# A change to a kernel

A Trainium2 kernel in Tile. Each change is traced through the code before it is run; then its result is given, and at the end why.

## The kernel

This version passes the check below. Parts that the changes do not touch are left out, as marked.

~~~python
from contextlib import ExitStack
import numpy as np
import concourse.bacc as bacc
import concourse.bass as bass
import concourse.tile as tile
from concourse import mybir
from concourse.bass_utils import run_bass_kernel_spmd
F32 = mybir.dt.float32
I32 = mybir.dt.int32
U8 = mybir.dt.uint8
AF = mybir.ActivationFunctionType
ALU = mybir.AluOpType
AX = mybir.AxisListType
P = 128
D = 256
S = 32
NB = P // S
J = 257
JK = J + S
H = 16
DH = 64
HD = H * DH
HS = D // H
# ... lines 24 to 29 stand in the diff
BIG = 3.0e38
FAR = 1.0e6
C_ID = 0
C_ONE = C_ID + P
C_TRI = C_ONE + P
C_PAIR = C_TRI + P
# ... lines 36 to 39 left out
C_COS = C_CAUS + S
C_SIN = C_COS + LAT
C_SLOT = C_SIN + LAT
C_END = C_SLOT + E
def constants():
# ... lines 45 to 49 left out
    for a in range(2):
        at = C_PAIR + a * 32
# ... lines 52 to 64 left out
def done(steps):
    for _ in steps:
        pass
class Kernel:
    def __init__(self, ctx, tc, a, out):
        self.ctx, self.tc, self.nc, self.a, self.out = ctx, tc, tc.nc, a, out
        self.nt = out.shape[0] // P
        self.nb = self.nt * NB
        self.const = ctx.enter_context(tc.tile_pool(name="const", bufs=1))
        self.psA = ctx.enter_context(tc.tile_pool(name="psA", bufs=3, space=bass.MemoryType.PSUM))
        self.psT = ctx.enter_context(tc.tile_pool(name="psT", bufs=2, space=bass.MemoryType.PSUM))
        self.psY = ctx.enter_context(tc.tile_pool(name="psY", bufs=3, space=bass.MemoryType.PSUM))
        self.psB = self.psY
        self.small = ctx.enter_context(tc.tile_pool(name="small", bufs=4))
    def bank(self, pool, name):
        return pool.tile([P, 512], F32, name=name, tag="bank")
    def load(self, pool, name, shape, src):
        t = pool.tile(shape, F32, name=name)
        self.nc.sync.dma_start(t, src)
        return t
    def row(self, pool, name, src, n):
        return self.load(pool, name, [P, n], src.partition_broadcast(P))
# ... lines 87 to 102 left out
    def layernorm(self, out, x):
        p, n = x.shape[0], x.shape[1]
        mv, rs = self.stats(x, n)
        for i in range(n):
            self.nc.vector.tensor_scalar(
                out[:, i, :], x[:, i, :], mv[:p, i, 0:1], rs[:p, i : i + 1], ALU.subtract, ALU.mult
            )
    def transposed(self, out, x):
        nc = self.nc
        ps = self.bank(self.psT, "psT")
        for k in range(2):
            nc.tensor.transpose(ps[:, k * P : (k + 1) * P], x[:, k * P : (k + 1) * P], self.ident)
        nc.any.tensor_copy(out, ps[:, : 2 * P].rearrange("p (a b) -> p a b", a=2))
    def normed(self, t):
# ... lines 117 to 119 left out
        zT = self.wk.tile([P, 2, P], F32, name="zT")
# ... lines 121 to 123 left out
    def product(self, ps, lhs, rhs):
        n = len(lhs)
        for i in range(n):
            self.nc.tensor.matmul(ps, lhsT=lhs[i], rhs=rhs[i], start=(i == 0), stop=(i == n - 1))
    def add_to_x(self, t, ps, bias=None):
# ... lines 129 to 167 left out
    def keyed(self, sim, sizes, tail=None):
        nc = self.nc
        at = self.atp.tile([P, len(sizes) - (tail is not None), 512], F32, name="at")
        at = [at[:, j, :] for j in range(at.shape[1])]
# ... lines 172 to 174 left out
        for j, n in enumerate(sizes):
            ps = self.bank(self.psT, "psT")
            for g in range(4):
                nc.tensor.transpose(ps[:n, g * P : (g + 1) * P], sim[:, g, k0 : k0 + n], self.ident)
            nc.any.tensor_copy(at[j][:n, :], ps[:n, :])
            k0 += n
        return at if tail is not None else [at[j][:n, :] for j, n in enumerate(sizes)]
    def weighed(self, yT, b, at, values):
        for kc in range(2):
            ps = self.bank(self.psY, "psY")
            self.product(ps, [v[:, kc * P : (kc + 1) * P] for v in values], at)
            self.nc.any.tensor_copy(
                yT[:, kc, :, b * S : (b + 1) * S], ps.rearrange("p (h i) -> p h i", h=H)
# ... lines 188 to 194 stand in the diff
                for odd in range(2):
                    h = 2 * (4 * half + p) + odd
                    self.product(
                        ps[DH * odd : DH * odd + DH, p * P : (p + 1) * P],
                        [wv[:, k, h * DH : (h + 1) * DH] for k in range(2)],
                        [yT[:, k, h, :] for k in range(2)],
                    )
            nc.any.tensor_copy(
                oT[:, 4 * half : 4 * half + 4, :].rearrange("p a b -> p (a b)"), ps
            )
        yield
        ps = self.bank(self.psY, "psY")
        self.product(ps[:, :D], [oT[:, p, :] for p in range(8)], [wo[:, p, :] for p in range(8)])
# ... lines 208 to 218 left out
    def attend_self(self, t, e, recip, v, wo, bias):
# ... lines 220 to 230 left out
        ps = self.bank(self.psY, "psY")
# ... lines 232 to 247 left out
        oT = self.wk.tile([P, 2, P], F32, name="oTs")
        self.transposed(oT, o.rearrange("p a b -> p (a b)"))
        yield
        ps = self.bank(self.psY, "psY")
        self.product(ps[:, :D], [oT[:, k, :] for k in range(2)], [wo[:, k, :] for k in range(2)])
        self.add_to_x(t, ps[:, :D], bias)
    def run(self):
        tc, nc, a = self.tc, self.nc, self.a
        c = self.load(self.const, "c", [P, C_END], a["consts"])
        self.ident = c[:, C_ID:C_ONE]
# ... lines 258 to 260 left out
        self.spread = c[:, C_SPREAD:C_B8]
# ... lines 262 to 266 left out
        self.slot = c[:, C_SLOT:C_END]
        nc.scalar.preload_act_table_set("natural_log_exp_and_others")
        self.mhalf = self.const.tile([P, 1], F32, name="mhalf")
        nc.vector.memset(self.mhalf, -0.5)
        self.x = self.const.tile([P, self.nt, D], F32, name="x")
        for t in range(self.nt):
            nc.sync.dma_start(self.x[:, t, :], a["x"][t * P : (t + 1) * P, :])
# ... lines 274 to 394 stand in the diff
        yield from self.self_first(t, sw, swo, sg)
        yield from self.route(t, gw)
    def self_first(self, t, sw, swo, sg):
        nc = self.nc
        _, zT = yield from self.normed(t)
        qk = self.wk.tile([P, 2 * H, HS], F32, name="qk1", bufs=1)
        ps = self.bank(self.psA, "psA")
        self.product(ps, [zT[:, k, :] for k in range(2)], [sw[:, k, : 2 * D] for k in range(2)])
        v3 = ps.rearrange("p (h d) -> p h d", d=HS)
        sq = self.wk.tile([P, 2 * H, HS], F32, name="sq1", bufs=1)
        nc.scalar.activation(sq, v3, AF.Square)
        ss = self.small.tile([P, 2 * H], F32, name="ss1")
        nc.vector.tensor_reduce(ss, sq, AX.X, ALU.add)
        self.rsqrt(ss, ss, 1.0 / HS, float(np.finfo(np.float32).eps))
# ... lines 409 to 412 left out
        ps = self.bank(self.psA, "psA")
# ... lines 414 to 418 left out
        ps = self.bank(self.psT, "psT")
# ... lines 420 to 423 left out
        qT = self.wk.tile([P, 2, P], F32, name="qT1")
# ... lines 425 to 437 left out
        ps = self.bank(self.psB, "psB")
        for b in range(NB):
            for k in range(2):
                nc.tensor.matmul(
                    ps[b * S : (b + 1) * S, k * D : (k + 1) * D],
                    lhsT=qT[:, k, b * S : (b + 1) * S],
# ... lines 444 to 446 left out
                )
        e = self.wk.tile([P, H, S], F32, name="e", bufs=self.eb)
        nc.any.tensor_copy(e.rearrange("p a b -> p (a b)"), ps)
        recip = self.softmax_heads(e)
        yield
        yield from self.attend_self(t, e, recip, v, swo, None)
# ... lines 453 to 458 stand in the diff
            [zT[:, k, :] for k in range(2)],
            [gw[:, k, :] for k in range(2)],
        )
        sgt = self.sgate[:, t : t + 1]
        nc.scalar.activation(sgt, ps[:, E : E + 1], AF.Exp, scale=-1.0)
        nc.vector.tensor_scalar(sgt, sgt, 1.0, None, ALU.add)
# ... lines 465 to 467 left out
        nc.vector.tensor_reduce(mx, ps[:, :E], AX.X, ALU.max, negate=True)
        pr = self.wk.tile([P, E], F32, name="pr")
        nc.scalar.activation(pr, ps[:, :E], AF.Exp, bias=mx, accum_out=sm)
        nc.vector.reciprocal(sm, sm)
        nc.vector.tensor_scalar(pr, pr, sm, None, ALU.mult)
# ... lines 473 to 482 left out
        ps = self.bank(self.psA, "psA")
# ... lines 484 to 498 left out
        far = self.small.tile([P, TOPK], F32, name="far")
        nc.vector.tensor_scalar(far, v8, 0.0, FAR, ALU.is_equal, ALU.mult)
        nc.vector.tensor_tensor(far, far, v8, ALU.add)
        fi = self.small.tile([P, TOPK], I32, name="fi")
        nc.vector.tensor_copy(fi, far)
        for k in range(TOPK):
            d = nc.gpsimd.indirect_dma_start(
                out=self.buf[:, :],
                out_offset=bass.IndirectOffsetOnAxis(ap=fi[:, k : k + 1], axis=0),
                in_=z[:, 0, :],
                in_offset=None,
                bounds_check=E * CAP,
                oob_is_err=False,
# ... lines 512 to 548 stand in the diff
                        [dn[:, f, :] for f in range(FS // P)],
                    )
# ... lines 551 to 611 stand in the diff
                between = {0: lambda t=t: done(self.self_second(t, *lat)), 2: lambda t=t: done(self.ffn(t, *ffn))}
            for f in between.values():
                f()
# ... lines 615 to 621 stand in the diff
                at = (4 * half + p) * P
                self.product(
                    ps[:, p * P : (p + 1) * P],
                    [wq[:, k, at : at + P] for k in range(2)],
                    [zT[:, k, :] for k in range(2)],
                )
            nc.scalar.mul(qT[:, 4 * half : 4 * half + 4, :].rearrange("p a b -> p (a b)"), ps, float(DH) ** -0.5)
        qk = self.keys_into_queries(qT, wkT)
        yT = self.wk.tile([P, 2, H, P], F32, name="yT", bufs=1)
        def scores(b):
            g = t * NB + b
            cx = kp.tile([P, 2, D], F32, name="cx")
            nc.sync.dma_start(cx, a["ctx"][g, : J - 1, :].rearrange("(k p) d -> p k d", p=P))
            cl = kp.tile([1, D], F32, name="cl")
            nc.sync.dma_start(cl, a["ctx"][g, J - 1 :, :])
            xT = kp.tile([P, 2, J], F32, name="xT")
            nc.sync.dma_start(xT, a["ctxT"][g].rearrange("(k p) j -> p k j", p=P))
            sim = kp.tile([P, 4, J], F32, name="sim")
            for hg in range(4):
                ps = self.bank(self.psB, "psB")
                self.product(
                    ps[:, :J],
                    [qk[:, k, b, hg * P : (hg + 1) * P] for k in range(2)],
                    [xT[:, k, :] for k in range(2)],
                )
                nc.any.tensor_copy(sim[:, hg, :], ps[:, :J])
            return cx, cl, sim
        ahead = scores(0)
        for b in range(NB):
            cx, cl, sim = ahead
            self.softmax_rows(sim, J)
            if b + 1 < NB:
                ahead = scores(b + 1)
            if b in between:
                between[b]()
            self.weighed(yT, b, self.keyed(sim, [P, P, 1]), [cx[:, 0, :], cx[:, 1, :], cl])
        yield from self.heads_out(t, yT, wv, wo, bo)
    def latent_weights(self, w):
        tc, nc, a = self.tc, self.nc, self.a
        wl = w.tile([P, 2, 2 * H * LAT], F32, name="wl")
        bl = w.tile([P, 2 * H * LAT], F32, name="bl")
        wvo = w.tile([P, 2, D], F32, name="wvo")
        bvo = w.tile([P, D], F32, name="bvo")
        wqk = w.tile([P, NB, LAT], F32, name="wqk")
# ... lines 666 to 672 stand in the diff
                nc.sync.dma_start(cb[:, k : k + 1], a["c_attnb"][k * P : (k + 1) * P].unsqueeze(1))
            rep = p.tile([P, 2, LAT], F32, name="rep")
            for g in range(8):
                nc.sync.dma_start(rep[g * HS : (g + 1) * HS, 0, :], a["c_q2lT"])
                nc.sync.dma_start(rep[g * HS : (g + 1) * HS, 1, :], a["c_kv2lT"])
            cbb = p.tile([P, 6, P], F32, name="cbb")
# ... lines 679 to 682 left out
            for s in range(2):
# ... lines 684 to 691 left out
                for hc in range(2):
                    at = s * H * LAT + hc * D
# ... lines 694 to 751 left out
    def self_second(self, t, wl, bl, wvo, bvo, wqk, bqk, wo, bo):
        nc = self.nc
        _, zT = yield from self.normed(t)
        lat = self.wk.tile([P, 2 * H, LAT], F32, name="lat", bufs=1)
# ... lines 756 to 761 left out
        ps = self.bank(self.psA, "psA")
# ... lines 763 to 775 left out
        ps = self.bank(self.psT, "psT")
        for k in range(4):
            nc.tensor.transpose(ps[:, k * P : (k + 1) * P], latf[:, k * P : (k + 1) * P], self.ident)
        qT = self.wk.tile([P, 4 * P], F32, name="qTl")
        nc.any.tensor_copy(qT, ps)
        ps = self.bank(self.psB, "psB")
# ... lines 782 to 784 left out
        ps = self.bank(self.psT, "psT")
# ... lines 786 to 798 left out
        ps = self.bank(self.psB, "psB")
# ... lines 800 to 808 left out
        e = self.wk.tile([P, H, S], F32, name="e", bufs=self.eb)
        nc.vector.tensor_tensor(
            e,
            ps.rearrange("p (h j) -> p h j", h=H),
            self.causal.unsqueeze(1).to_broadcast([P, H, S]),
            ALU.add,
        )
        recip = self.softmax_heads(e)
        yield from self.attend_self(t, e, recip, v, wo, bo)
    def ffn_weights(self, w):
# ... lines 819 to 825 stand in the diff
            for lT, r, out in ((left[0], right, mid), (left[1], mid, m)):
                for c in range(2):
                    ps = self.bank(self.psA, "psA")
                    self.product(
                        ps[:, :D], [lT[:, k, c * P : (c + 1) * P] for k in range(2)], [r[:, k, :] for k in range(2)]
                    )
                    nc.any.tensor_copy(out[:, c, :], ps[:, :D])
        return m, bias
    def ffn(self, t, m, bias):
        nc = self.nc
        _, zT = yield from self.normed(t)
        ps = self.bank(self.psA, "psA")
        self.product(ps[:, :D], [zT[:, k, :] for k in range(2)], [m[:, k, :] for k in range(2)])
        y = self.wk.tile([P, D], F32, name="yf")
        nc.vector.tensor_tensor(y, ps[:, :D], bias, ALU.add)
        nc.scalar.activation(y, y, AF.Tanh)
        nc.gpsimd.tensor_tensor(y, y, self.x[:, t, :], ALU.add)
        nc.sync.dma_start(self.out[t * P : (t + 1) * P, :], y)
class CrossFirst:
    def __init__(self, k, kp, wq, wk, wv, wo, gx, bx, gl, bl, bo, gam, xl, xlT):
        self.k, self.kp = k, kp
        self.wq, self.wk_, self.wv, self.wo = wq, wk, wv, wo
        self.gx, self.bx, self.gl, self.bl, self.bo, self.gam = gx, bx, gl, bl, bo, gam
        self.xl, self.xlT = xl, xlT
        self.own, self.held, self.cx = {}, {}, {}
# ... lines 851 to 867 stand in the diff
            k.product(
# ... lines 869 to 875 stand in the diff
                q[:, 8 * n : 8 * n + 8, :], v, self.gam.unsqueeze(1).to_broadcast([P, 8, DH]), ALU.mult
            )
        nc.vector.tensor_scalar(ss, ss, float(DH) * 1e-16, None, ALU.max)
        nc.scalar.activation(ss, ss, AF.Ln)
        nc.scalar.activation(ss, ss, AF.Exp, scale=-0.5)
        nc.gpsimd.tensor_tensor(q, q, ss.unsqueeze(2).to_broadcast([P, H, DH]), ALU.mult)
        yield
        yield
        yield
        qbd = k.qbd
        for half in range(2):
            ps = k.bank(k.psT, "psT")
            for p in range(4):
                m = 4 * half + p
                nc.tensor.transpose(
                    ps[:, p * P : (p + 1) * P],
                    q[:, 2 * m : 2 * m + 2, :].rearrange("p a b -> p (a b)"),
                    k.ident,
                )
            for odd in range(2):
                r = slice(DH * odd, DH * odd + DH)
                nc.any.tensor_copy(
# ... lines 898 to 906 stand in the diff
        self.own[t] = ln, lnT, qbd, mb
        yield
    def load(self, s):
        cx = self.cx[s] = self.kp.tile([P, 2, D], F32, name="cx", bufs=6)
        self.k.nc.sync.dma_start(cx, self.k.a["ctx"][s, : J - 1, :].rearrange("(k p) d -> p k d", p=P))
    def prepare(self, s):
        k, nc, cx = self.k, self.k.nc, self.cx[s]
        k.layernorm(cx, cx)
        nc.gpsimd.tensor_tensor(cx, cx, self.gx.unsqueeze(1).to_broadcast([P, 2, D]), ALU.mult)
        nc.gpsimd.tensor_tensor(cx, cx, self.bx.unsqueeze(1).to_broadcast([P, 2, D]), ALU.add)
    def keys(self, s):
        k, kp = self.k, self.kp
        nc, a = k.nc, k.a
        t, b = divmod(s, NB)
        ln, lnT = self.own[t][:2]
        cx = self.cx.pop(s)
        c3 = k.c3[s % 3]
        nc.sync.dma_start(c3[:S, :], ln[b * S : (b + 1) * S, 0, :])
        nc.sync.dma_start(c3[S : S + 1, :], self.xl[s : s + 1, 0, :])
        xT = kp.tile([P, 2, JK], F32, name="xT")
        ps = k.bank(k.psT, "psT")
        for c in range(2):
            for j in range(2):
                nc.tensor.transpose(
                    ps[:, (2 * c + j) * P : (2 * c + j + 1) * P], cx[:, j, c * P : (c + 1) * P], k.ident
                )
        nc.scalar.copy(xT[:, :, : J - 1], ps.rearrange("p (k j) -> p k j", k=2))
        nc.gpsimd.tensor_copy(xT[:, :, J - 1 : JK - 1], lnT[:, :, b * S : (b + 1) * S])
        nc.gpsimd.tensor_copy(xT[:, :, JK - 1 :], self.xlT[:, :, s : s + 1])
        kT = kp.tile([P, 8, JK], F32, name="kT", bufs=1)
        sq = [None, None]
        for p in range(8):
            ps = k.bank(k.psA, "psA")
            k.product(
                ps[:, :JK],
                [self.wk_[:, c, p * P : (p + 1) * P] for c in range(2)],
                [xT[:, c, :] for c in range(2)],
            )
            if p % 2:
                nc.scalar.copy(kT[:, p, :], ps[:, :JK])
            else:
                nc.vector.tensor_copy(kT[:, p, :], ps[:, :JK])
            if p % 4 == 3:
                sq[p // 4] = kp.tile([P, 4, JK], F32, name="sq")
                nc.scalar.activation(sq[p // 4], kT[:, p - 3 : p + 1, :], AF.Square)
        self.held[s] = cx, c3, kT, sq
    def norms(self, s):
        k, kp = self.k, self.kp
        nc = k.nc
        cx, c3, kT, sq = self.held[s]
        ps = k.bank(k.psB, "psB")
        for odd in range(2):
            for g in range(4):
                p = 2 * g + odd
                nc.tensor.matmul(
                    ps[g * 32 : (g + 1) * 32, :JK],
                    lhsT=k.pair[odd],
                    rhs=sq[p // 4][:, p % 4, :],
                    start=(odd == 0),
                    stop=(odd == 1),
                )
        nk = kp.tile([P, JK], F32, name="nk")
        nc.vector.tensor_scalar(nk, ps[:, :JK], float(DH) * 1e-16, None, ALU.max)
        nc.scalar.activation(nk, nk, AF.Ln)
        self.held[s] = cx, c3, kT, nk
    def spread(self, s):
        k, kp = self.k, self.kp
        nc = k.nc
        cx, c3, kT, nk = self.held[s]
        rk = kp.tile([P, 4, JK], F32, name="rk", bufs=3)
        for g in range(4):
            r = slice(g * 32, (g + 1) * 32)
            ps = k.bank(k.psB, "psR")
            nc.tensor.matmul(ps[:, :JK], lhsT=k.spread[r, :], rhs=nk[r, :], start=True, stop=True)
            nc.scalar.activation(rk[:, g, :], ps[:, :JK], AF.Exp, scale=-0.5)
        self.held[s] = cx, c3, kT, rk
    def scores(self, s):
        k = self.k
        nc = k.nc
        t, b = divmod(s, NB)
        _, _, qbd, mb = self.own[t]
        _, _, kT, sim = self.held[s]
        for g in range(4):
            ps = k.bank(k.psB, "psB")
            for odd in range(2):
                nc.tensor.matmul(
                    ps[odd * DH : (odd + 1) * DH, :JK],
                    lhsT=qbd[:, 2 * g + odd, b, :, :].rearrange("p a b -> p (a b)"),
                    rhs=kT[:, 2 * g + odd, :],
                    start=True,
                    stop=True,
                )
            nc.vector.tensor_tensor(sim[:, g, :], ps[:, :JK], sim[:, g, :], ALU.mult)
        nc.gpsimd.tensor_tensor(sim, sim, mb[:, b, :].unsqueeze(1).to_broadcast([P, 4, JK]), ALU.add)
        k.softmax_rows(sim, JK)
    def weigh(self, s):
        k = self.k
        cx, c3, _, sim = self.held.pop(s)
        self.weights = k.keyed(sim, [P, P, S + 1], k.atl[s % 2]), [cx[:, 0, :], cx[:, 1, :], c3]
    def values(self, s):
# ... lines 1007 to 1013 stand in the diff
    wkv = g["L0_xattn_Wkv"]
    T = np.transpose
    out = {
        "consts": constants(),
        "x": g["x"].reshape(-1, D),
        "ctx": g["ctx_1024"],
        "ctxT": T(g["ctx_1024"], (0, 2, 1)),
        "mask": g["mask_BxS2_bf1"].view(np.uint8),
        "a_gx": g["L0_xattn_ln_x_g"],
        "a_bx": g["L0_xattn_ln_x_b"],
        "a_gl": g["L0_xattn_ln_l_g"],
        "a_bl": g["L0_xattn_ln_l_b"],
        "a_gq": g["L0_xattn_qn_g"],
        "a_gk": g["L0_xattn_kn_g"],
        "a_wq": g["L0_xattn_Wq"],
        "a_wk": wkv[:, :HD],
        "a_wv": wkv[:, HD:],
        "a_wo": g["L0_xattn_Wout"],
        "a_bo": g["L0_xattn_bout"],
        "s_wqkvT": np.concatenate([T(g["L0_attn_Wq"]), T(g["L0_attn_Wk"]), T(g["L0_attn_Wv"])], axis=1),
        "s_woT": T(g["L0_attn_Wo"]),
        "s_gq": g["L0_attn_qn_w"],
        "s_gk": g["L0_attn_kn_w"],
        "m_gate": g["L0_ffn_gate_w"],
# ... lines 1038 to 1045 stand in the diff
        "b_wo": g["L1_xattn_wo"].reshape(HD, D),
        "b_bo": g["L1_xattn_bo"],
        "c_attn": g["L1_attn_c_attn_w"],
        "c_attnb": g["L1_attn_c_attn_b"],
        "c_q2lT": T(g["L1_attn_q2l_w"]),
        "c_q2lb": g["L1_attn_q2l_b"],
# ... lines 1052 to 1079 left out
~~~

## The check

Each version is built for the chip and then run in the instruction-level simulator with its race detector on. The run must end, and the outputs must be finite and agree with the reference within bounds. A version can fail by a data race, a semaphore race, a deadlock, NaN or inf, wrong values, a read of memory that it has not written, or a refusal by the build. The simulator fills memory that was never written with NaN and refuses most reads of bytes that still belong to an earlier tile. Tile gives a tile its slot at its first write; tiles of one tag take their slots in the order in which the code first writes them, while other ready work may be reordered; a deadlock over slots is found when the kernel is built. The race detector takes semaphore waits and drains, with what follows from them, as order. Queue order serves between TensorE's matmuls and transposes, except in the row-tile case below; on another engine it does not order a compute instruction's write after an earlier compute instruction's read, whatever the distance. It also counts as data races, when nothing orders them, two engines on one PSUM bank and 32-partition quadrant, reads included; two matmuls from different row tiles of one tiling mode into one bank and quadrant; and two Pool instructions in which different Q7 cores both read or both write the same 16 partitions, the cores being counted from each operand's start partition. A wait on an engine's compute instruction covers its earlier compute instructions. Most reads of SBUF or PSUM bytes last written under another tensor's name are refused, padding included.

## Change 1, to the kernel above

~~~diff
--- before.py
+++ after.py
@@ -24,6 +24,8 @@
 LAT = 32
 E = 64
 CAP = 128
+GT = 4
+AHEAD = 12
 TOPK = 8
 FI = 128
 FS = 512
@@ -188,7 +190,7 @@
             )
     def heads_out(self, t, yT, wv, wo, bias):
         nc = self.nc
-        oT = self.wk.tile([P, 8, P], F32, name="oT", tag="q", bufs=1)
+        oT = self.wkh.tile([P, 8, P], F32, name="oT", tag="q", bufs=1)
         for half in range(2):
             ps = self.bank(self.psY, "psY")
             for p in range(4):
@@ -274,121 +276,129 @@
         dram = self.ctx.enter_context(tc.tile_pool(name="dram", bufs=1, space=bass.MemoryType.DRAM))
         self.buf = dram.tile([1 + E * CAP, D], F32, name="buf")
         self.oute = dram.tile([1 + E * CAP, D], F32, name="oute")
-        self.moe = ExitStack()
-        self.moep = self.moe.enter_context(tc.tile_pool(name="moep", bufs=1))
-        self.before()
-        self.experts()
-        self.moe.close()
+        self.zs = [dram.tile([P, 2, GT, P], F32, name=f"zs{g}") for g in range(self.nt // GT)]
+        self.moep = self.ctx.enter_context(tc.tile_pool(name="moep", bufs=1))
+        with tc.manual_schedule(engines={mybir.EngineType.PE}):
+            left = ExitStack()
+            slot, tails = self.before(left)
+            left.close()
+            left = ExitStack()
+            self.experts(left, slot, tails)
+            left.close()
         self.after()
-    def before(self):
+        self.right.close()
+    def pool(self, ctx, name, bufs, side=None):
+        return ctx.enter_context(self.tc.tile_pool(name=name, bufs=bufs, side=side, reuse_waits="tile"))
+    def before(self, ctx):
         self.eb = 1
         tc, nc, a = self.tc, self.nc, self.a
-        with ExitStack() as ctx:
-            w = ctx.enter_context(tc.tile_pool(name="w0", bufs=1))
-            self.wk = ctx.enter_context(tc.tile_pool(name="wk0", bufs=2))
-            self.qkp = ctx.enter_context(tc.tile_pool(name="qkp0", bufs=1))
-            self.atp = ctx.enter_context(tc.tile_pool(name="atp0", bufs=1))
-            self.bdp = ctx.enter_context(tc.tile_pool(name="bdp0", bufs=1))
-            kp = ctx.enter_context(tc.tile_pool(name="kp0", bufs=2))
-            wq = self.load(w, "wq", [P, 2, HD], a["a_wq"].rearrange("(k p) n -> p k n", p=P))
-            wk = self.load(w, "wk", [P, 2, HD], a["a_wk"].rearrange("(k p) n -> p k n", p=P))
-            wv = self.load(w, "wv", [P, 2, HD], a["a_wv"].rearrange("(k p) n -> p k n", p=P))
-            wo = self.load(w, "wo", [P, 8, D], a["a_wo"].rearrange("(k p) n -> p k n", p=P))
-            gx, bx, gl, bl, bo = (
-                self.row(w, n, a[n], D) for n in ("a_gx", "a_bx", "a_gl", "a_bl", "a_bo")
-            )
-            gam = self.row(w, "gam", a["a_gq"], DH)
-            gk = self.row(w, "gk", a["a_gk"], DH)
-            nc.gpsimd.tensor_tensor(gam, gam, gk, ALU.mult)
-            nc.gpsimd.tensor_scalar(gam, gam, float(DH) ** 0.5, None, ALU.mult)
-            sw = self.load(w, "sw", [P, 2, 3 * D], a["s_wqkvT"].rearrange("(k p) n -> p k n", p=P))
-            swo = self.load(w, "swo", [P, 2, D], a["s_woT"].rearrange("(k p) n -> p k n", p=P))
-            sg = self.row(w, "sg", a["s_gq"], HS)
-            sgk = self.row(w, "sgk", a["s_gk"], HS)
-            nc.gpsimd.tensor_tensor(sg, sg, sgk, ALU.mult)
-            nc.gpsimd.tensor_scalar(sg, sg, float(HS) ** -0.5, None, ALU.mult)
-            gw = w.tile([P, 2, E + 1], F32, name="gw")
-            nc.sync.dma_start(gw[:, :, :E], a["m_gate"].rearrange("(k p) n -> p k n", p=P))
-            nc.sync.dma_start(gw[:, :, E:], a["m_sgate"].rearrange("(k p) n -> p k n", p=P))
-            nb = self.nb
-            xl = w.tile([nb, 1, D], F32, name="xl")
-            nc.sync.dma_start(xl[:, 0, :], a["ctx"][:, J - 1, :])
-            self.layernorm(xl, xl)
-            nc.gpsimd.tensor_tensor(xl[:, 0, :], xl[:, 0, :], gx[:nb, :], ALU.mult)
-            nc.gpsimd.tensor_tensor(xl[:, 0, :], xl[:, 0, :], bx[:nb, :], ALU.add)
-            xlT = w.tile([P, 2, nb], F32, name="xlT")
-            ps = self.bank(self.psT, "psT")
-            for k in range(2):
-                nc.tensor.transpose(
-                    ps[:, k * nb : (k + 1) * nb], xl[:, 0, k * P : (k + 1) * P], self.ident[:nb, :nb]
-                )
-            nc.any.tensor_copy(xlT.rearrange("p a b -> p (a b)"), ps[:, : 2 * nb])
-            m = self.moep
-            self.w8 = m.tile([P, self.nt, TOPK], F32, name="w8")
-            self.idx = m.tile([P, self.nt, TOPK], I32, name="idx")
-            self.sgate = m.tile([P, self.nt], F32, name="sgate")
-            self.count = m.tile([P, E], F32, name="count")
-            nc.gpsimd.memset(self.count, 0.0)
-            self.qbd = w.tile([P, 8, NB, 2, S], F32, name="qbd")
-            self.c3 = [w.tile([P, D], F32, name=f"c3{i}") for i in range(3)]
-            self.atl = [w.tile([P, 512], F32, name=f"atl{i}") for i in range(2)]
-            for x in (self.qbd, *self.c3, *self.atl):
-                nc.gpsimd.memset(x, 0.0)
-            zero = self.atl[1].rearrange("p (k d) -> p k d", k=2)
-            for i in range(E * CAP // (2 * P)):
-                nc.gpsimd.dma_start(
-                    self.buf[1 + i * 2 * P : 1 + (i + 1) * 2 * P, :].rearrange("(k p) d -> p k d", p=P),
-                    zero,
-                )
-            nc.gpsimd.dma_start(self.oute[0:1, :], zero[0:1, 0, :])
-            nc.gpsimd.dma_start(self.buf[0:1, :], zero[0:1, 0, :])
-            cross = CrossFirst(self, kp, wq, wk, wv, wo, gx, bx, gl, bl, bo, gam, xl, xlT)
-            n = self.nb
-            cross.load(0)
-            cross.load(1)
-            done(cross.queries(0))
-            for i in range(2):
-                cross.load(i + 2)
-                cross.prepare(i)
-                cross.keys(i)
-                cross.norms(i)
-                cross.spread(i)
-                cross.scores(i)
-            cross.load(4)
-            cross.prepare(2)
-            fronts, tails = [], []
-            def slot():
-                for q in (tails, fronts):
-                    for g in list(q):
-                        if next(g, q) is q:
-                            q.remove(g)
-            with tc.manual_schedule(engines={mybir.EngineType.PE}):
-                for s in range(n):
-                    t, b = divmod(s, NB)
-                    if b == 0 and t + 1 < self.nt:
-                        fronts.append(cross.queries(t + 1))
-                    if s + 5 < n:
-                        cross.load(s + 5)
-                    if s + 2 < n:
-                        cross.keys(s + 2)
-                    slot()
-                    cross.weigh(s)
-                    if s + 2 < n:
-                        cross.norms(s + 2)
-                    cross.values(s)
-                    if s + 2 < n:
-                        cross.spread(s + 2)
-                    slot()
-                    if s + 2 < n:
-                        cross.scores(s + 2)
-                    if s + 3 < n:
-                        cross.prepare(s + 3)
-                    if b == NB - 1:
-                        tails.append(self.tail(t, cross.yT, wv, wo, bo, sw, swo, sg, gw))
-                    else:
-                        slot()
-                while tails:
-                    slot()
+        self.right = ExitStack()
+        wt = self.pool(self.right, "wt", 1, "right")
+        self.wk = self.pool(self.right, "wk0", 2, "right")
+        self.bdp = self.pool(self.right, "bdp0", 1, "right")
+        w = self.pool(ctx, "w0", 1)
+        self.wkx = self.wkh = self.pool(ctx, "wkx", 2)
+        self.atp = self.pool(ctx, "atp0", 1)
+        kp = self.pool(ctx, "kp0", 2)
+        wq = self.load(w, "wq", [P, 2, HD], a["a_wq"].rearrange("(k p) n -> p k n", p=P))
+        wk = self.load(w, "wk", [P, 2, HD], a["a_wk"].rearrange("(k p) n -> p k n", p=P))
+        wv = self.load(w, "wv", [P, 2, HD], a["a_wv"].rearrange("(k p) n -> p k n", p=P))
+        wo = self.load(w, "wo", [P, 8, D], a["a_wo"].rearrange("(k p) n -> p k n", p=P))
+        gx, bx, gl, bl, bo = (
+            self.row(w, n, a[n], D) for n in ("a_gx", "a_bx", "a_gl", "a_bl", "a_bo")
+        )
+        gam = self.row(w, "gam", a["a_gq"], DH)
+        gk = self.row(w, "gk", a["a_gk"], DH)
+        nc.gpsimd.tensor_tensor(gam, gam, gk, ALU.mult)
+        nc.gpsimd.tensor_scalar(gam, gam, float(DH) ** 0.5, None, ALU.mult)
+        sw = self.load(wt, "sw", [P, 2, 3 * D], a["s_wqkvT"].rearrange("(k p) n -> p k n", p=P))
+        swo = self.load(wt, "swo", [P, 2, D], a["s_woT"].rearrange("(k p) n -> p k n", p=P))
+        sg = self.row(wt, "sg", a["s_gq"], HS)
+        sgk = self.row(wt, "sgk", a["s_gk"], HS)
+        nc.gpsimd.tensor_tensor(sg, sg, sgk, ALU.mult)
+        nc.gpsimd.tensor_scalar(sg, sg, float(HS) ** -0.5, None, ALU.mult)
+        gw = wt.tile([P, 2, E + 1], F32, name="gw")
+        nc.sync.dma_start(gw[:, :, :E], a["m_gate"].rearrange("(k p) n -> p k n", p=P))
+        nc.sync.dma_start(gw[:, :, E:], a["m_sgate"].rearrange("(k p) n -> p k n", p=P))
+        nb = self.nb
+        xl = w.tile([nb, 1, D], F32, name="xl")
+        nc.sync.dma_start(xl[:, 0, :], a["ctx"][:, J - 1, :])
+        self.layernorm(xl, xl)
+        nc.gpsimd.tensor_tensor(xl[:, 0, :], xl[:, 0, :], gx[:nb, :], ALU.mult)
+        nc.gpsimd.tensor_tensor(xl[:, 0, :], xl[:, 0, :], bx[:nb, :], ALU.add)
+        xlT = w.tile([P, 2, nb], F32, name="xlT")
+        ps = self.bank(self.psT, "psT")
+        for k in range(2):
+            nc.tensor.transpose(
+                ps[:, k * nb : (k + 1) * nb], xl[:, 0, k * P : (k + 1) * P], self.ident[:nb, :nb]
+            )
+        nc.any.tensor_copy(xlT.rearrange("p a b -> p (a b)"), ps[:, : 2 * nb])
+        m = self.moep
+        self.w8 = m.tile([P, self.nt, TOPK], F32, name="w8")
+        self.idx = m.tile([P, self.nt, TOPK], I32, name="idx")
+        self.sgate = m.tile([P, self.nt], F32, name="sgate")
+        self.count = m.tile([P, E], F32, name="count")
+        nc.gpsimd.memset(self.count, 0.0)
+        self.qbd = w.tile([P, 8, NB, 2, S], F32, name="qbd")
+        self.c3 = [w.tile([P, D], F32, name=f"c3{i}") for i in range(3)]
+        self.atl = [w.tile([P, 512], F32, name=f"atl{i}") for i in range(2)]
+        for x in (self.qbd, *self.c3, *self.atl):
+            nc.gpsimd.memset(x, 0.0)
+        zero = self.atl[1].rearrange("p (k d) -> p k d", k=2)
+        for i in range(E * CAP // (2 * P)):
+            nc.gpsimd.dma_start(
+                self.buf[1 + i * 2 * P : 1 + (i + 1) * 2 * P, :].rearrange("(k p) d -> p k d", p=P),
+                zero,
+            )
+        nc.gpsimd.dma_start(self.oute[0:1, :], zero[0:1, 0, :])
+        nc.gpsimd.dma_start(self.buf[0:1, :], zero[0:1, 0, :])
+        cross = CrossFirst(self, kp, wq, wk, wv, wo, gx, bx, gl, bl, bo, gam, xl, xlT)
+        n = self.nb
+        cross.load(0)
+        cross.load(1)
+        done(cross.queries(0))
+        for i in range(2):
+            cross.load(i + 2)
+            cross.prepare(i)
+            cross.keys(i)
+            cross.norms(i)
+            cross.spread(i)
+            cross.scores(i)
+        cross.load(4)
+        cross.prepare(2)
+        fronts, tails = [], []
+        def slot():
+            for q in (tails, fronts):
+                for g in list(q):
+                    if next(g, q) is q:
+                        q.remove(g)
+        for s in range(n):
+            t, b = divmod(s, NB)
+            if b == 0 and t + 1 < self.nt:
+                fronts.append(cross.queries(t + 1))
+            if s + 5 < n:
+                cross.load(s + 5)
+            if s + 2 < n:
+                cross.keys(s + 2)
+            slot()
+            cross.weigh(s)
+            if s + 2 < n:
+                cross.norms(s + 2)
+            cross.values(s)
+            if s + 2 < n:
+                cross.spread(s + 2)
+            slot()
+            if s + 2 < n:
+                cross.scores(s + 2)
+            if s + 3 < n:
+                cross.prepare(s + 3)
+            if b == NB - 1:
+                tails.append(self.tail(t, cross.yT, wv, wo, bo, sw, swo, sg, gw))
+            else:
+                slot()
+        slot()
+        slot()
+        return slot, tails
     def tail(self, t, yT, wv, wo, bo, sw, swo, sg, gw):
         yield from self.heads_out(t, yT, wv, wo, bo)
         yield
@@ -453,6 +463,7 @@
     def route(self, t, gw):
         nc = self.nc
         z, zT = yield from self.normed(t)
+        nc.sync.dma_start(self.zs[t // GT][:, :, t % GT, :], zT)
         ps = self.bank(self.psA, "psA")
         self.product(
             ps[:, : E + 1],
@@ -512,37 +523,61 @@
             )
             self.tc.declare_no_dep(d.ins, group="scatter", reason="rows differ")
             self.tc.add_to_no_dep_group("scatter", d.ins)
-    def experts(self):
+    def experts(self, ctx, slot, tails):
         tc, nc, a = self.tc, self.nc, self.a
         nt = self.nt
-        with ExitStack() as ctx:
-            w = ctx.enter_context(tc.tile_pool(name="w1", bufs=1))
-            wp = ctx.enter_context(tc.tile_pool(name="wp1", bufs=4))
-            self.wk = wk = ctx.enter_context(tc.tile_pool(name="wk1", bufs=3))
-            gu = self.load(w, "sgu", [P, 2, 2 * FS], a["m_sgu"].rearrange("(k p) n -> p k n", p=P))
-            dn = self.load(w, "sdn", [P, FS // P, D], a["m_sdn"].rearrange("(k p) n -> p k n", p=P))
-            g = min(4, nt)
-            for t0 in range(0, nt, g):
-                n = min(g, nt - t0) * P
-                zT = wk.tile([P, 2, g * P], F32, name="zTg", bufs=2)
-                for t in range(t0, t0 + n // P):
-                    z = wk.tile([P, 1, D], F32, name="z")
-                    self.layernorm(z, self.x[:, t : t + 1, :])
-                    self.transposed(zT[:, :, (t - t0) * P : (t - t0 + 1) * P], z[:, 0, :])
-                act = wk.tile([P, FS // P, g * P], F32, name="act", bufs=2)
+        w = self.pool(ctx, "w1", 1)
+        wk = self.pool(ctx, "wk1", 3)
+        gu = self.load(w, "sgu", [P, 2, 2 * FS], a["m_sgu"].rearrange("(k p) n -> p k n", p=P))
+        dn = self.load(w, "sdn", [P, FS // P, D], a["m_sdn"].rearrange("(k p) n -> p k n", p=P))
+        weights, rows, mid = {}, {}, {}
+        def weigh(e):
+            if e < E:
+                t = weights[e] = wk.tile([P, 3 * D], F32, name="we", bufs=AHEAD + 1)
+                nc.sync.dma_start(t, a["m_ew"][e])
+        def fetch(e):
+            if e < E:
+                t = rows[e] = wk.tile([P, D], F32, name="be", bufs=4)
+                nc.sync.dma_start(t, self.buf[1 + e * CAP : 1 + (e + 1) * CAP, :])
+        def turn(e):
+            if e < E:
+                t = wk.tile([P, 2, P], F32, name="beT")
+                self.transposed(t, rows.pop(e))
+                mid[e] = t
+        def inner(e):
+            if e < E:
+                t, we = mid.pop(e), weights[e]
+                ps = self.bank(self.psA, "psA")
+                for half in range(2):
+                    self.product(
+                        ps[:, half * P : (half + 1) * P],
+                        [we[:, k * D + half * FI : k * D + (half + 1) * FI] for k in range(2)],
+                        [t[:, k, :] for k in range(2)],
+                    )
+                act = mid[e] = wk.tile([P, P], F32, name="eact")
+                nc.scalar.activation(act, ps[:, :P], AF.Silu)
+                nc.vector.tensor_tensor(act, act, ps[:, P : 2 * P], ALU.mult)
+        def outer(e):
+            ps = self.bank(self.psY, "psY")
+            self.product(ps[:, :D], [mid.pop(e)], [weights.pop(e)[:, 2 * D :]])
+            oe = wk.tile([P, D], F32, name="oe")
+            nc.any.tensor_copy(oe, ps[:, :D])
+            nc.scalar.dma_start(self.oute[1 + e * CAP : 1 + (e + 1) * CAP, :], oe)
+        def shared():
+            for g in range(nt // GT):
+                zT = wk.tile([P, 2, GT * P], F32, name="zTg", bufs=2)
+                nc.sync.dma_start(zT.rearrange("p k n -> p (k n)"), self.zs[g].rearrange("p k t i -> p (k t i)"))
+                act = wk.tile([P, FS // P, GT * P], F32, name="act", bufs=2)
                 for f in range(FS // P):
                     pg, pu = self.bank(self.psA, "psA"), self.bank(self.psB, "psB")
                     for ps, at in ((pg, f * P), (pu, FS + f * P)):
-                        self.product(
-                            ps[:, :n],
-                            [gu[:, k, at : at + P] for k in range(2)],
-                            [zT[:, k, :n] for k in range(2)],
-                        )
-                    nc.scalar.activation(act[:, f, :n], pg[:, :n], AF.Silu)
-                    nc.vector.tensor_tensor(act[:, f, :n], act[:, f, :n], pu[:, :n], ALU.mult)
-                for t in range(t0, t0 + n // P):
+                        self.product(ps, [gu[:, k, at : at + P] for k in range(2)], [zT[:, k, :] for k in range(2)])
+                    nc.scalar.activation(act[:, f, :], pg, AF.Silu)
+                    nc.vector.tensor_tensor(act[:, f, :], act[:, f, :], pu, ALU.mult)
+                    yield
+                for t in range(g * GT, (g + 1) * GT):
                     ps = self.bank(self.psY, "psY")
-                    at = (t - t0) * P
+                    at = t % GT * P
                     self.product(
                         ps[:, :D],
                         [act[:, f, at : at + P] for f in range(FS // P)],
@@ -551,61 +586,68 @@
                     nc.vector.scalar_tensor_tensor(
                         self.x[:, t, :], ps[:, :D], self.sgate[:, t : t + 1], self.x[:, t, :], ALU.mult, ALU.add
                     )
-            for e in range(E):
-                weg = wp.tile([P, 2, 2 * FI], F32, name="weg")
-                nc.sync.dma_start(weg, a["m_egu"][e].rearrange("(k p) n -> p k n", p=P))
-                wed = wp.tile([P, D], F32, name="wed")
-                nc.sync.dma_start(wed, a["m_edn"][e])
-                be = wk.tile([P, D], F32, name="be")
-                nc.sync.dma_start(be, self.buf[1 + e * CAP : 1 + (e + 1) * CAP, :])
-                beT = wk.tile([P, 2, P], F32, name="beT")
-                self.transposed(beT, be)
-                ps = self.bank(self.psA, "psA")
-                for half in range(2):
-                    self.product(
-                        ps[:, half * P : (half + 1) * P],
-                        [weg[:, k, half * FI : (half + 1) * FI] for k in range(2)],
-                        [beT[:, k, :] for k in range(2)],
-                    )
-                act = wk.tile([P, P], F32, name="eact")
-                nc.scalar.activation(act, ps[:, :P], AF.Silu)
-                nc.vector.tensor_tensor(act, act, ps[:, P : 2 * P], ALU.mult)
-                ps = self.bank(self.psY, "psY")
-                self.product(ps[:, :D], [act], [wed])
-                oe = wk.tile([P, D], F32, name="oe")
-                nc.any.tensor_copy(oe, ps[:, :D])
-                nc.scalar.dma_start(self.oute[1 + e * CAP : 1 + (e + 1) * CAP, :], oe)
-            for t in range(nt):
-                for k in range(TOPK):
-                    y = wk.tile([P, D], F32, name="y", bufs=8)
-                    nc.gpsimd.indirect_dma_start(
-                        out=y,
-                        out_offset=None,
-                        in_=self.oute[:, :],
-                        in_offset=bass.IndirectOffsetOnAxis(ap=self.idx[:, t, k : k + 1], axis=0),
-                        bounds_check=E * CAP,
-                        oob_is_err=False,
-                    )
-                    nc.vector.scalar_tensor_tensor(
-                        self.x[:, t, :], y, self.w8[:, t, k : k + 1], self.x[:, t, :], ALU.mult, ALU.add
-                    )
+                    yield
+        for e in range(AHEAD):
+            weigh(e)
+        while tails:
+            slot()
+        self.right.close()
+        self.right = ExitStack()
+        yp = self.pool(self.right, "yp", 6, "right")
+        self.w2 = self.pool(self.right, "w2", 1, "right")
+        for e in range(3):
+            fetch(e)
+        side = shared()
+        for i in range(6):
+            next(side)
+        turn(0)
+        turn(1)
+        inner(0)
+        for e in range(E):
+            weigh(e + AHEAD)
+            fetch(e + 3)
+            turn(e + 2)
+            if e % 2 == 0:
+                next(side, None)
+            inner(e + 1)
+            outer(e)
+            if e == AHEAD:
+                self.after_weights()
+        for t in range(nt):
+            for k in range(TOPK):
+                y = yp.tile([P, D], F32, name="y")
+                nc.gpsimd.indirect_dma_start(
+                    out=y,
+                    out_offset=None,
+                    in_=self.oute[:, :],
+                    in_offset=bass.IndirectOffsetOnAxis(ap=self.idx[:, t, k : k + 1], axis=0),
+                    bounds_check=E * CAP,
+                    oob_is_err=False,
+                )
+                nc.vector.scalar_tensor_tensor(
+                    self.x[:, t, :], y, self.w8[:, t, k : k + 1], self.x[:, t, :], ALU.mult, ALU.add
+                )
+    def after_weights(self):
+        a, w = self.a, self.w2
+        wq = self.load(w, "wq", [P, 2, HD], a["b_wq"].rearrange("(k p) n -> p k n", p=P))
+        wkT = self.load(w, "wkT", [P, 8, D], a["b_wkT"].rearrange("(k p) n -> p k n", p=P))
+        wv = self.load(w, "wv", [P, 2, HD], a["b_wv"].rearrange("(k p) n -> p k n", p=P))
+        wo = self.load(w, "wo", [P, 8, D], a["b_wo"].rearrange("(k p) n -> p k n", p=P))
+        bo = self.row(w, "bo", a["b_bo"], D)
+        self.weights = wq, wkT, wv, wo, bo
+        self.lat = self.latent_weights(w)
+        self.ffnw = self.ffn_weights(w)
     def after(self):
         self.eb = 2
         tc, nc, a = self.tc, self.nc, self.a
         with ExitStack() as ctx:
-            w = ctx.enter_context(tc.tile_pool(name="w2", bufs=1))
-            wq = self.load(w, "wq", [P, 2, HD], a["b_wq"].rearrange("(k p) n -> p k n", p=P))
-            wkT = self.load(w, "wkT", [P, 8, D], a["b_wkT"].rearrange("(k p) n -> p k n", p=P))
-            wv = self.load(w, "wv", [P, 2, HD], a["b_wv"].rearrange("(k p) n -> p k n", p=P))
-            wo = self.load(w, "wo", [P, 8, D], a["b_wo"].rearrange("(k p) n -> p k n", p=P))
-            bo = self.row(w, "bo", a["b_bo"], D)
-            lat = self.latent_weights(w)
-            ffn = self.ffn_weights(w)
-            self.wk = ctx.enter_context(tc.tile_pool(name="wk2", bufs=2))
-            self.qkp = ctx.enter_context(tc.tile_pool(name="qkp2", bufs=1))
-            self.atp = ctx.enter_context(tc.tile_pool(name="atp2", bufs=2))
-            self.bdp = ctx.enter_context(tc.tile_pool(name="bdp2", bufs=1))
-            kp = ctx.enter_context(tc.tile_pool(name="kp2", bufs=3))
+            wq, wkT, wv, wo, bo = self.weights
+            lat, ffn = self.lat, self.ffnw
+            self.wk = self.wkh = self.pool(ctx, "wk2", 2)
+            self.qkp = self.pool(ctx, "qkp2", 1)
+            self.atp = self.pool(ctx, "atp2", 2)
+            self.bdp = self.pool(ctx, "bdp2", 1)
+            kp = self.pool(ctx, "kp2", 3)
             between = {}
             for t in range(self.nt):
                 done(self.cross_second(t, kp, wq, wkT, wv, wo, bo, between))
@@ -615,7 +657,7 @@
     def cross_second(self, t, kp, wq, wkT, wv, wo, bo, between):
         nc, a = self.nc, self.a
         _, zT = yield from self.normed(t)
-        qT = self.wk.tile([P, 8, P], F32, name="qT")
+        qT = self.wk.tile([P, 8, P], F32, name="qT", bufs=1)
         for half in range(2):
             ps = self.bank(self.psA, "psA")
             for p in range(4):
@@ -666,7 +708,7 @@
         bqk = w.tile([P, 1], F32, name="bqk")
         wo = self.load(w, "cproj", [P, 2, D], a["c_projT"].rearrange("(k p) n -> p k n", p=P))
         bo = self.row(w, "cprojb", a["c_projb"], D)
-        with tc.tile_pool(name="lw", bufs=1) as p:
+        with tc.tile_pool(name="lw", bufs=1, side="right", reuse_waits="tile") as p:
             ca = self.load(p, "ca", [P, 6, D], a["c_attn"].rearrange("(k p) n -> p k n", p=P))
             cb = p.tile([P, 6], F32, name="cb")
             for k in range(6):
@@ -819,7 +861,7 @@
         tc, nc, a = self.tc, self.nc, self.a
         m = w.tile([P, 2, D], F32, name="ffm")
         bias = self.row(w, "ffb", a["f_b"], D)
-        with tc.tile_pool(name="fw", bufs=1) as p:
+        with tc.tile_pool(name="fw", bufs=1, side="right", reuse_waits="tile") as p:
             left = [self.load(p, n, [P, 2, D], a[n].rearrange("(k p) n -> p k n", p=P)) for n in ("f_a1T", "f_wT")]
             right = self.load(p, "f_a2", [P, 2, D], a["f_a2"].rearrange("(k p) n -> p k n", p=P))
             mid = p.tile([P, 2, D], F32, name="mid")
@@ -851,17 +893,17 @@
     def queries(self, t):
         k = self.k
         nc, a = k.nc, k.a
-        ln = k.wk.tile([P, 1, D], F32, name="ln")
+        ln = k.wkx.tile([P, 1, D], F32, name="ln")
         k.layernorm(ln, k.x[:, t : t + 1, :])
         k.layernorm(ln, ln)
         nc.gpsimd.tensor_tensor(ln[:, 0, :], ln[:, 0, :], self.gl, ALU.mult)
         nc.gpsimd.tensor_tensor(ln[:, 0, :], ln[:, 0, :], self.bl, ALU.add)
         yield
-        lnT = k.wk.tile([P, 2, P], F32, name="lnT")
+        lnT = k.wkx.tile([P, 2, P], F32, name="lnT")
         k.transposed(lnT, ln[:, 0, :])
         self.own[t] = ln, lnT
         yield
-        q = k.wk.tile([P, H, DH], F32, name="q", tag="q", bufs=1)
+        q = k.wkx.tile([P, H, DH], F32, name="q", tag="q", bufs=1)
         ss = k.small.tile([P, H], F32, name="ss")
         for n in range(2):
             ps = k.bank(k.psA, "psA")
@@ -869,7 +911,7 @@
                 ps, [lnT[:, c, :] for c in range(2)], [self.wq[:, c, n * 512 : (n + 1) * 512] for c in range(2)]
             )
             v = ps.rearrange("p (h d) -> p h d", d=DH)
-            sq = k.wk.tile([P, 8, DH], F32, name="qsq", bufs=1)
+            sq = k.wkx.tile([P, 8, DH], F32, name="qsq", bufs=1)
             nc.scalar.activation(sq, v, AF.Square)
             nc.vector.tensor_reduce(ss[:, 8 * n : 8 * n + 8], sq, AX.X, ALU.add)
             nc.vector.tensor_tensor(
@@ -898,9 +940,9 @@
                     qbd[r, 4 * half : 4 * half + 4, :, odd, :],
                     ps[r, :].rearrange("p (m b i) -> p m b i", m=4, b=NB),
                 )
-        mu = k.wk.tile([P, NB, J], U8, name="mu", bufs=1)
+        mu = k.wkx.tile([P, NB, J], U8, name="mu", bufs=1)
         nc.sync.dma_start(mu, a["mask"][t * NB : (t + 1) * NB, :].partition_broadcast(P))
-        mb = k.wk.tile([P, NB, JK], F32, name="mb", bufs=1)
+        mb = k.wkx.tile([P, NB, JK], F32, name="mb", bufs=1)
         nc.gpsimd.memset(mb[:, :, J - 1 : JK - 1], 0.0)
         nc.gpsimd.tensor_scalar(mb[:, :, : J - 1], mu[:, :, : J - 1], 1.0, BIG, ALU.subtract, ALU.mult)
         nc.gpsimd.tensor_scalar(mb[:, :, JK - 1 :], mu[:, :, J - 1 :], 1.0, BIG, ALU.subtract, ALU.mult)
@@ -1007,7 +1049,7 @@
         k = self.k
         b = s % NB
         if b == 0:
-            self.yT = k.wk.tile([P, 2, H, P], F32, name="yT", bufs=1)
+            self.yT = k.wkx.tile([P, 2, H, P], F32, name="yT", bufs=1)
         k.weighed(self.yT, b, *self.weights)
 def arrays(i):
     g = {k: np.asarray(v) for k, v in i.items()}
@@ -1038,8 +1080,10 @@
         "m_sgate": g["L0_ffn_shared_gate_w"],
         "m_sgu": g["L0_ffn_shared_gate_up_w"],
         "m_sdn": g["L0_ffn_shared_down_w"],
-        "m_egu": g["L0_ffn_expert_gate_up_w"],
-        "m_edn": g["L0_ffn_expert_down_w"],
+        "m_ew": np.concatenate(
+            [g["L0_ffn_expert_gate_up_w"].reshape(E, 2, P, D)[:, 0], g["L0_ffn_expert_gate_up_w"].reshape(E, 2, P, D)[:, 1], g["L0_ffn_expert_down_w"]],
+            axis=2,
+        ),
         "b_wq": g["L1_xattn_wq"].reshape(D, HD),
         "b_wkT": T(g["L1_xattn_wk"].reshape(D, HD)),
         "b_wv": g["L1_xattn_wv"].reshape(D, HD),
~~~

### Trace

1. The hunks in order.
 - Constants `GT = 4`, `AHEAD = 12`.
 - `heads_out`: `oT` moves to `self.wkh`, still tag `q`, one slot.
 - `run`: DRAM tiles `zs{g}` are added. `moep` lives in `self.ctx`. One manual PE schedule covers `before` and `experts`, and left and right pool stacks replace the nested contexts.
 - `before`: weights split into `w0` (left) and `wt` (right), work into `wkx` and `wk0`. `qkp0` goes. Two `slot()` calls end it instead of a full drain.
 - `route`: a DMA of `zT` to `zs`.
 - `experts`: a pipeline with dicts `weights`, `rows`, `mid`, a generator `shared`, gathers through `yp`, and `after_weights` at `e == 12`.
 - `after`: takes ready weights. `qT` gets one slot. `lw` and `fw` go right.
 - `queries`, `values`: tiles move to `wkx`.
 - `arrays`: `m_ew` replaces two arrays.

2. `oT` and tag `q`. In `before`, `self.wkx = self.wkh` is one pool, so `q` and `oT` still share one slot, first written in code order. In `after`, `self.wkh` is `wk2`, where `oT` was before. Closed.

3. Does a tail touch a closed left pool? `tail` holds `yT` (`wkx`) and `wv, wo, bo` (`w0`), used only by `heads_out`. For the last t it is appended at `b == NB - 1`, where no slot follows in that trip. The first closing `slot()` runs both halves to the printed `yield`, so `yT` and `wv` are read. The second runs the product with `wo`, then what ends `heads_out`, and stops at `tail`'s own `yield`. Line 208, presumably the residual add with `bo`, is left out, but it follows that product directly. The rest takes `sw, swo, sg, gw` from `wt`. The tail of t-1 had 3+3+3+2 = 11 slots before this. `attend_self` and `self_first` print `self.wk`, which is `wk0` on the right. Closed for the printed lines.

4. Are fronts unfinished when the left closes? `queries(nt-1)` is appended at the first trip of t = nt-2 and gets 11 slots there. Its printed yields number six, plus the end. It is finished in time.

5. `self.zs[t // GT][:, :, t % GT, :]` is [128, 2, 128], equal to `zT`. Reading back, `(k t i)` gives column k·512 + t·128 + i, and `zT[:, k, :]` has 512 columns in that order. All four writes of a group precede its read, because `while tails: slot()` stands before `next(side)`. Both sides name the same DRAM tile, so Tile orders them. The Trainium skill says one queue does not order dependent DMAs and that the completion semaphore does; Tile supplies that wait.

6. Does `nt` divide by `GT`, and does `shared` finish? It has 8 yields per group, 2·nt in all. Six steps come first, then one for each even e: 32. That is 38, enough to run to the end for nt up to 18. `nt` is set by the inputs and not printed. The capacity 64·128 = 8192 equals 1024 tokens times `TOPK` 8, which suggests nt = 8. Then 16 yields are used and the generator ends in the loop, well before the gathers. At nt = 8 `zs` has two tiles and the index t // 4 is at most 1. Not settled for an odd size, but the evidence favours 8.

7. Expert indices. First trip e = 0: before it weights 0 to 11, rows 0 to 2, `turn(0)`, `turn(1)`, `inner(0)`. The trip loads weight 12 and row 3, turns 2, does `inner(1)`, `outer(0)`. Middle, e = 30: weight 42, row 33, turn 32, inner 31, outer 30. Last, e = 63: all guards fail except `outer(63)`, whose `mid` and weight remain. `mid[e]` changes from `beT` to `act` inside `inner(e)`, and `outer(e)` pops `act`. Closed.

8. Slots. When weight e+12 is first written, weights e to e+11 are live: 13 with it, and there are 13 slots; the slot taken was freed by `outer(e-1)`. `be` has at most two live against 4. `beT` has e+1 and e+2 against 3, and `eact` two against 3. Can program order on PE deadlock? Each PE instruction needs only results of earlier code. In `shared`, `pg` takes `psA` and `pu` takes `psY`, each read before more are required. Closed.

9. Do weight loads block the sync queue ahead of a tail's DMA? They wait for left tiles of `before`. Every accessor of those was emitted earlier, up to step 3's `heads_out`, and none waits on a later tail. No cycle.

10. `m_ew`. Gate-up [64, 256, 256] reshaped to (E, 2, P, 256) gives k halves of [E, 128, 256]; down is [E, 128, 256]. The joined row is 768 long. `we[:, k*D + half*FI : ...]` is the row block k, columns half·128. The down part starts at 2·256. The stationary [128, 128] and moving [128, 128] or [128, 256] operands are legal, and the outputs fit a bank.

11. Does `buf` hold the last scatter when fetched? The no-dependency group covers scatters only. `fetch` follows the drained tails, and Tile orders its DMA after those. `oute` row 0 is still zeroed, and the gathers come after all `outer` calls.

12. `after_weights` runs with `self.wk` and `self.bdp` pointing at closed pools. The earlier code also called `latent_weights` after both `wk1` and `bdp0` had closed, with nothing assigned in between; the left-out lines therefore cannot be taking tiles from them. Its `lw` and `fw` open and close on the right above `yp` and `w2`: last in, first out. Pool names differ.

13. Space. `wk1` is `we` 39 KiB, `be` 4, `beT` 3, `eact` 1.5, `oe` 3, `zTg` 8, `act` 16, about 74.5, and `w1` adds 12. The right side holds `yp` 6, `w2` about 55, and the transient `lw`. With x and constants this stays far from 208 unless `lw` is large. In `after`, `yp` (6 KiB) and `moep` (under 1) are new while one 4 KiB `qT` slot goes, so growth is near 3 KiB; that total cannot be formed from the printed lines. In `before` the same tiles are divided between two sides.

14. Is one slot for `qT` a cycle? It is filled in two halves, read by `keys_into_queries`, and next written in the following tile. No.

15. Does a reused region carry stale names? `we`, `be`, `zTg`, `act`, `eact` and `oe` are fully written before reads. A gather into `y` relies on `idx` in range, unchanged by the diff. PSUM reads are of columns just written: `[:, :256]`, or whole banks by N = 512.

16. PSUM and engines. `Silu` reads `pg` in `psA`, and VectorE reads `pu` in `psY`, one PSUM input each. For an expert, VectorE's read of the bank waits for the `Silu` result. No Pool instruction touches PSUM. The final x updates in `shared` come after all tails have read x in `route`.

17. Weighing: no printed fault. The riskiest new access is the reuse of the left pools while the last tail lives, closed by the two `slot()` calls that carry `heads_out` past its last use of `w0`. What stays open is the unseen space total in `after` and the size nt. The forecast is a pass.

Verdict before the run: it passes the check (chance of passing: 77 in 100).

### Result

The version passed the check. It also gave the right result on a Trainium2 chip.

## Why change 1 passed

A near version produced NaN or inf:

~~~text
NonfiniteError: zs3_99 has 32768 nan elements, 25%
~~~

From that version to this one:

~~~diff
--- before.py
+++ after.py
@@ -281,8 +281,8 @@
         with tc.manual_schedule(engines={mybir.EngineType.PE}):
             left = ExitStack()
-            tail = self.before(left)
+            slot, tails = self.before(left)
             left.close()
             left = ExitStack()
-            self.experts(left, tail)
+            self.experts(left, slot, tails)
             left.close()
         self.after()
@@ -399,5 +399,5 @@
         slot()
         slot()
-        return tails[-1]
+        return slot, tails
     def tail(self, t, yT, wv, wo, bo, sw, swo, sg, gw):
         yield from self.heads_out(t, yT, wv, wo, bo)
@@ -524,5 +524,5 @@
             self.tc.declare_no_dep(d.ins, group="scatter", reason="rows differ")
             self.tc.add_to_no_dep_group("scatter", d.ins)
-    def experts(self, ctx, tail):
+    def experts(self, ctx, slot, tails):
         tc, nc, a = self.tc, self.nc, self.a
         nt = self.nt
@@ -590,5 +590,6 @@
         for e in range(AHEAD):
             weigh(e)
-        done(tail)
+        while tails:
+            slot()
         self.right.close()
         self.right = ExitStack()
~~~

The easiest place to break was the end of `before`: two closing `slot()` calls do not finish every tail. The tail of t = nt-1 is appended at `b == NB - 1` and gets 2 slots; the one before it gets 3+3+3+2 = 11, then 2, so 13. Each `slot()` advances a tail by one yield, and `route`, which writes `self.zs[t // GT][:, :, t % GT, :]`, comes last.

The line that keeps it right is `while tails:` / `slot()`, ahead of `shared` and `fetch`. The near version returned only `tails[-1]` and ran `done(tail)`, so any other unfinished tail was dropped and its DMA to `zs` was never issued. A `zs` tile holds 128·2·4·128 = 131072 elements, so 32768, 25%, is exactly one t. The missing t in `zs3` is likely 14, the tail before the last; the message does not name it. Its scatter into `buf`, also in `route`, would be missing too.

The deciding rule, that a generator performs only what it is advanced to, comes from the code; that unwritten memory is NaN comes from the check. With all tails drained, the read-back follows four writes under the same tile name, and Tile orders them.

The trace in hindsight. The forecast was right; step 5 decided it, citing `while tails: slot()`, although step 17 named the pool reuse as riskiest. Step 6 is false in "the evidence favours 8": the name `zs3` requires nt of at least 16. So its "zs has two tiles" becomes at least four. With 16, `shared` yields 32 times against 38 advances, the 32nd yield coming at e = 50. Step 8's "at most two live" is false: rows 0, 1 and 2 are live before the loop, still within 4. Step 13's `moep` "under 1" is false at nt = 16: 512+512+64+256 = 1344 bytes. The passing run settles the space in `after` and the end of `shared`. Steps 3 and 12 rested partly on left-out lines.

To carry over. When generators advanced in turn are handed to a later phase, count how many can still be unfinished there, and check that all of them, not only the newest, are drained before anything reads what their last part writes.
